# A change to a kernel

A Trainium2 kernel in raw Bass. Each change is traced through the code before it is run; then its result is given, and at the end why.

## The inputs

From the reference program:

~~~python
kernel_name = 'mk_adj_resnorm_d4_adj_256_e5f05c'
~~~

The reference program's inputs, by name, type and shape:

~~~text
x: float32 [128, 64, 256]
adj: float32 [64, 64]
L0_gnn_W1: float32 [256, 128]
L0_gnn_b1: float32 [128]
L0_gnn_W2: float32 [128, 256]
L0_gnn_b2: float32 [256]
L1_gnn_W1: float32 [512, 256]
L1_gnn_b1: float32 [512]
L1_gnn_g1: float32 [512]
L1_gnn_be1: float32 [512]
L1_gnn_W2: float32 [256, 512]
L1_gnn_b2: float32 [256]
L1_gnn_g2: float32 [256]
L1_gnn_be2: float32 [256]
L2_gnn_W_lin: float32 [256, 256]
L2_gnn_W_val: float32 [256, 256]
L2_gnn_a: float32 [4, 64]
L2_gnn_W_out: float32 [256, 256]
L2_gnn_src: int32 [512]
L2_gnn_dst: int32 [512]
L3_gnn_Wg0: float32 [256, 256]
L3_gnn_bg0: float32 [256]
L3_gnn_Wg1: float32 [256, 256]
L3_gnn_bg1: float32 [256]
L3_gnn_Wih: float32 [4, 1024, 256]
L3_gnn_Whh: float32 [4, 1024, 256]
L3_gnn_bih: float32 [4, 1024]
L3_gnn_bhh: float32 [4, 1024]
~~~

## The kernel

This version passes the check below. Parts that the changes do not touch are left out, as marked.

~~~python
from contextlib import ExitStack, contextmanager
import concourse.bass as bass
from concourse import mybir
F32 = mybir.dt.float32
BF16 = mybir.dt.bfloat16
F16 = mybir.dt.float16
I32 = mybir.dt.int32
ALU = mybir.AluOpType
ACT = mybir.ActivationFunctionType
AX = mybir.AxisListType.X
P = 128
N = 64
D = 256
# ... lines 14 to 20 left out
class Chain:
    def __init__(self, eng, sem, entries):
        self.eng, self.sem, self.entries, self.n, self.turns = eng, sem, entries, 0, 0
    def go(self, ins):
        ins.then_inc(self.sem, 1)
        self.n += 1
    def link(self, ins):
        self.go(ins)
        self.eng.wait_ge(self.sem, self.turns + self.n)
    @contextmanager
    def loop(self, count, per_turn, start=0):
        at, outer = self.n, self.turns
        self.eng.sem_inc(self.entries, 1)
        with self.eng.Fori(start, start + count) as i:
            self.turns = outer + (i - start) * per_turn
            yield i
            assert self.n - at == per_turn, (self.n - at, per_turn)
        self.n, self.turns = at + count * per_turn, outer
TABLES = dict(eye=N, not_eye=N, below=N, first=N, from_first=N, tie=N, sub=N, sup=N, same=LEVELS * N,
# ... lines 40 to 46 left out
def constant_tables():
# ... lines 48 to 50 left out
    parts = dict(eye=p == c, not_eye=p != c, below=p > c + 1, first=p == c + 1, from_first=p > c,
# ... lines 52 to 57 left out
class Mem:
    def __init__(self, nc, ctx):
        self.nc, self.ctx = nc, ctx
        self.ps = ctx.enter_context(nc.psum_tensor("ps", [P, 8 * 512], F32))
    def sb(self, name, shape, dt=F32):
        return self.ctx.enter_context(self.nc.sbuf_tensor(name, shape, dt))
    def sem(self, name):
        return self.ctx.enter_context(self.nc.semaphore(name))
def scope(nc, ctx):
    held = []
    def sb(name, shape, dt=F32):
        return ctx.enter_context(nc.sbuf_tensor(name, shape, dt))
    def sem(name):
        held.append(ctx.enter_context(nc.semaphore(name)))
        return held[-1]
# ... lines 73 to 78 left out
    sem.clear = clear
    return sb, sem
def spectral_basis(nc, m, io):
    with ExitStack() as ctx:
        sb, sem = scope(nc, ctx)
        at, width = table_slices()
        tab = sb("tab", [N, width])
        T = {k: tab[:, a:b] for k, (a, b) in at.items()}
        eye = T["eye"]
        adj2 = sb("adj2", [N, 2, N])
        ones = sb("ones", [N, P])
# ... lines 90 to 96 stand in the diff
        heads, rhos, pick = sb("heads", [N, LEVELS]), sb("rhos", [N, LEVELS]), sb("pick", [N, LEVELS, N])
        big = [sb(f"big{i}", [N, N]) for i in range(14)]
        dup = sb("dup", [N, 2 * P])
        ps = m.ps
        tables_in = sem("tables_in")
        adj_in = sem("adj_in")
        bd_zero = sem("bd_zero")
        bd_adj_in = sem("bd_adj_in")
# ... lines 105 to 113 stand in the diff
        reflectors = N - 2
        def c(i, w=1):
            return col[:, i:i + w]
        with nc.Block() as block:
            @block.sync
            def _(sp):
                sp.dma_start(tab[:, :], io["tables"]).then_inc(tables_in, 16)
                sp.dma_start(adj2[:, 0, :], io["adj"]).then_inc(adj_in, 16)
                sp.dma_start(adj2[:, 1, :], io["adj_t"]).then_inc(adj_in, 16)
                sp.wait_ge(tables_in, 16)
                sp.wait_ge(adj_in, 32)
                load_weights(m, io, sp)
                sp.wait_ge(bd_zero, 1)
                for h in range(2):
                    sp.dma_start(m.bd_adj[h * N:(h + 1) * N, h * N:(h + 1) * N], io["adj_t"]).then_inc(bd_adj_in, 16)
                sp.wait_ge(bd_adj_in, 32)
            @block.gpsimd
            def _(pool):
                pool.memset(m.bd_adj[:, :], 0.0).then_inc(bd_zero, 1)
                pool.wait_ge(tables_in, 16)
                pool.wait_ge(adj_in, 32)
                load_rows(m, io, pool)
                pool.memset(m.bd_u[:, :], 0.0).then_inc(bd_zero, 1)
                pool.memset(m.bd_ut[:, :], 0.0).then_inc(bd_zero, 1)
                pool.memset(m.bd_hat[:, :], 0.0).then_inc(bd_zero, 1)
            @block.scalar
# ... lines 140 to 148 stand in the diff
                    act.wait_ge(sq2_in, l * 2 + 2)
                    act.activation(c(59), c(58), ACT.Sqrt).then_inc(sq2_out, 1)
            @block.tensor
            def _(pe):
                pe.wait_ge(tables_in, 16)
# ... lines 154 to 171 stand in the diff
                    mm = pe.matmul(ps[0:N, 512 + l:513 + l], T["same"][:, l * N:(l + 1) * N], heads[:, l:l + 1],
                                   start=True, stop=True)
                mm.then_inc(turn_out, 1)
                with pe.Fori(0, LEVELS) as l:
                    pe.wait_ge(turn_in, l * 4 + 3)
                    pe.matmul(ps[:, 512:512 + 2 * N], ones[:, :], W4[:, 0:2 * N], start=True, stop=True)\
                        .then_inc(turn_out, 1)
                    pe.wait_ge(turn_in, l * 4 + 4)
                    pe.matmul(ps[:, 1024:1024 + 3 * N], ones[:, :], W4[:, N:4 * N], start=True, stop=True)\
                        .then_inc(turn_out, 1)
                    pe.wait_ge(turn_in, l * 4 + 5)
                    pe.sem_inc(pe_turns, 1)
                    pe.matmul(ps[0:N, 0:N], big[8][:, :], eye, start=True, stop=True)
                    pe.matmul(ps[0:N, 512:512 + N], big[9][:, :], eye, start=True, stop=True).then_inc(turn_out, 1)
                    pe.wait_ge(turn_in, l * 4 + 6)
                    pe.sem_inc(pe_turns, 1)
# ... lines 188 to 190 left out
                pe.matmul(ps[0:N, 0:N], vt[:, :], eye, start=True, stop=True).then_inc(turn_out, 1)
                pe.wait_ge(turn_in, 4 * LEVELS + 4)
                pe.matmul(ps[:, 512:512 + N], dup[:, 0:P], big[0][:, :], start=True, stop=True)
                pe.matmul(ps[:, 1024:1024 + N], dup[:, P:2 * P], mat[:, N:2 * N], start=True, stop=True)\
                    .then_inc(turn_out, 1)
            @block.vector
            def _(dve):
                ch = Chain(dve, dve_step, dve_turns)
                link, go = ch.link, ch.go
                tt, ts, stt = dve.tensor_tensor, dve.tensor_scalar, dve.scalar_tensor_tensor
                A = mat[:, 0:N]
                dve.wait_ge(tables_in, 16)
                dve.wait_ge(adj_in, 32)
                link(dve.memset(ones[:, :], 1.0))
                link(dve.memset(col[:, :], 0.0))
                link(dve.tensor_reduce(c(0), adj2[:, :, :], mybir.AxisListType.XY, ALU.add))
                link(tt(big[0][:, :], adj2[:, 0, :], eye, ALU.mult))
                link(dve.tensor_reduce(c(1), big[0][:, :], AX, ALU.add))
                link(tt(c(2), c(0), c(1), ALU.subtract))
                link(ts(c(3), c(2), 1.0, None, ALU.add))
                link(dve.tensor_copy(c(0), c(2)))
                link(ts(c(1), c(2), 0.0, None, ALU.is_gt))
                ts(c(2), c(2), 1e-30, None, ALU.max).then_inc(sqrt_in, 1)
                dve.wait_ge(sqrt_out, 1)
                link(dve.reciprocal(c(4, 2), c(4, 2)))
                link(tt(c(4), c(4), c(1), ALU.mult))
                link(tt(big[1][:, :], adj2[:, 0, :], adj2[:, 1, :], ALU.add))
                link(ts(big[2][:, :], eye, c(0), None, ALU.mult))
                link(stt(big[1][:, :], big[1][:, :], -0.5, big[2][:, :], ALU.mult, ALU.add))
                link(tt(big[3][:, :], adj2[:, 0, :], eye, ALU.add))
                for h in range(2):
                    link(ts(dup[:, h * N:(h + 1) * N], big[1][:, :], c(4), None, ALU.mult))
                link(ts(dup[:, P:P + N], big[3][:, :], c(5), None, ALU.mult))
                dve.tensor_copy(dup[:, P + N:2 * P], dup[:, P:P + N]).then_inc(turn_in, 1)
                dve.wait_ge(turn_out, 1)
                link(ts(A, ps[0:N, 0:N], c(4), None, ALU.mult))
                link(dve.tensor_copy(mat[:, N:2 * N], eye))
                link(dve.tensor_copy(mat[:, 2 * N:3 * N], eye))
                dve.wait_ge(bd_zero, 4)
                link(ts(m.bd_hat[0:N, 0:N], ps[0:N, 512:512 + N], c(5), None, ALU.mult))
# ... lines 231 to 275 stand in the diff
                link(dve.tensor_reduce(c(0), big[0][:, :], AX, ALU.add))
                link(dve.tensor_reduce(c(1), big[1][:, :], AX, ALU.add))
                link(dve.tensor_reduce(c(3), big[2][:, :], AX, ALU.add))
                link(stt(c(2), c(1), -1.0, c(1), ALU.mult, ALU.max))
                link(stt(c(3), c(3), -1.0, c(3), ALU.mult, ALU.max))
                link(tt(c(0), c(0), c(2), ALU.subtract))
                link(tt(c(0), c(0), c(3), ALU.subtract))
                link(ts(c(4), c(1), 0.0, None, ALU.is_ge))
                link(ts(c(4), c(4), 2.0, -1.0, ALU.mult, ALU.add))
                link(tt(heads[:, :], T["headcol"], c(2).broadcast_to([N, LEVELS]), ALU.mult))
                ts(signs[:, :], eye, c(4), None, ALU.mult).then_inc(turn_in, 1)
# ... lines 287 to 289 left out
                link(tt(pick[:, :, :], T["head"].rearrange("p (l n) -> p l n", n=N),
                        sgn_row[:, None, :].broadcast_to([N, LEVELS, N]), ALU.mult))
                link(tt(pick[:, :, :], T["last"].rearrange("p (l n) -> p l n", n=N), pick[:, :, :], ALU.add))
                link(dve.tensor_copy(vt[:, :], eye))
                d, rho, z, abs_z, abs_d, nd, w, zr, mass = (c(i) for i in (0, 8, 28, 29, 30, 31, 32, 33, 34))
                largest, tol, gap, top, ntop, total, hi, half, value = (c(i) for i in range(35, 44))
                neg, right, start, both, shift, mu, own, s0, s1 = (c(i) for i in range(44, 53))
                num, den, z_next, close, keep, square, root, sq2, len2 = (c(i) for i in range(53, 62))
                same, off, part, off1, pad, wts, rest, tmp, fac, inv, new, z_row, origin, tmp2 = (
                    b[:, :] for b in big[0:14])
                with ch.loop(LEVELS, LEVEL_STEPS + 9 * NEWTON) as l:
                    go(tt(W4[:, 0:N], eye, d.broadcast_to([N, N]), ALU.mult))
                    go(stt(abs_d, d, -1.0, d, ALU.mult, ALU.max))
                    go(dve.tensor_copy(rho, rhos[:, bass.ds(l, 1)]))
                    go(dve.tensor_copy(same, T["same"][:, bass.ds(l * N, N)]))
                    link(tt(tmp, pick[:, bass.ds(l, 1), :], vt[:, :], ALU.mult))
                    link(dve.tensor_reduce(z, tmp, AX, ALU.add))
                    link(stt(abs_z, z, -1.0, z, ALU.mult, ALU.max))
                    link(stt(mass, abs_z, 1.0 / ROOT2, abs_d, ALU.mult, ALU.max))
                    ts(W4[:, N:2 * N], eye, mass, None, ALU.mult).then_inc(turn_in, 1)
# ... lines 310 to 313 left out
                    go(ts(off, ps[0:N, 512:512 + N], d, None, ALU.subtract))
                    link(dve.tensor_tensor_reduce(tmp2, ps[0:N, 512 + N:512 + 2 * N], same, 1.0, 0.0,
                                                  ALU.mult, ALU.max, largest))
                    link(ts(nd, zr, ROOT2 * 2.0 ** 21, largest, ALU.mult, ALU.is_gt))
                    go(ts(W4[:, N:2 * N], eye, z, nd, ALU.mult, ALU.mult))
                    go(ts(W4[:, 2 * N:3 * N], eye, nd, None, ALU.mult))
                    link(ts(W4[:, 3 * N:4 * N], eye, w, nd, ALU.mult, ALU.mult))
                    tt(z, z, nd, ALU.mult).then_inc(turn_in, 1)
                    go(stt(tmp, off, -1.0, off, ALU.mult, ALU.max))
                    link(tt(tmp2, T["tie"], off, ALU.subtract))
                    link(stt(tmp, tmp, TIE, tmp2, ALU.is_lt, ALU.mult))
                    link(tt(off, off, tmp, ALU.add))
# ... lines 326 to 333 left out
                    link(ts(tmp, off1, 0.0, BIG, ALU.is_le, ALU.mult))
                    go(ts(tol, largest, 8 * 2.0 ** -24, None, ALU.mult))
                    link(dve.tensor_tensor_reduce(tmp2, off1, tmp, 1.0, BIG, ALU.add, ALU.min, gap))
                    go(ts(ntop, gap, BIG / 2, None, ALU.is_le))
                    link(ts(top, gap, BIG / 2, None, ALU.is_gt))
                    link(tt(total, total, top, ALU.mult))
                    link(stt(hi, gap, ntop, total, ALU.mult, ALU.add))
                    link(ts(half, hi, 0.5, None, ALU.mult))
                    link(ts(tmp, off, half, None, ALU.subtract))
                    link(dve.reciprocal(tmp2, tmp))
                    link(dve.tensor_tensor_reduce(tmp, tmp2, wts, 1.0, 0.0, ALU.mult, ALU.add, value))
# ... lines 345 to 348 left out
                    link(stt(start, right, -2.0, both, ALU.mult, ALU.add))
                    go(stt(mu, start, 1.0, half, ALU.add, ALU.mult))
                    link(ts(origin, off, shift, None, ALU.subtract))
                    link(stt(tmp, origin, 0.0, part, ALU.is_equal, ALU.mult))
                    link(dve.tensor_tensor_reduce(tmp2, wts, tmp, 1.0, 0.0, ALU.mult, ALU.add, own))
                    link(tt(rest, wts, tmp2, ALU.subtract))
                    def newton_step():
                        link(ts(tmp, origin, mu, None, ALU.subtract))
                        link(dve.reciprocal(tmp2, tmp))
                        link(stt(fac, tmp2, 1.0, rest, ALU.mult, ALU.mult, accum_out=s0))
                        link(stt(tmp, fac, 1.0, tmp2, ALU.mult, ALU.mult, accum_out=s1))
                        link(tt(s1, s1, mu, ALU.mult))
                        go(stt(num, s1, mu, own, ALU.mult, ALU.add))
                        link(stt(den, s0, 1.0, s1, ALU.add, ALU.add))
                        link(dve.reciprocal(den, den))
                        link(tt(mu, num, den, ALU.mult))
                    with ch.loop(NEWTON // NEWTON_IN_TURN, 9 * NEWTON_IN_TURN) as _:
# ... lines 366 to 368 left out
                    link(ts(tmp, origin, mu, None, ALU.subtract))
                    go(tt(rest, T["not_eye"], off, ALU.mult))
                    link(ts(tmp2, tmp, 0.0, 1e-20, ALU.is_equal, ALU.mult))
                    go(ts(part, part, nd, None, ALU.mult))
                    link(tt(rest, rest, eye, ALU.subtract))
                    link(tt(tmp, tmp, tmp2, ALU.add))
                    go(dve.reciprocal(inv, tmp))
                    go(ts(tmp2, part, -1.0, 1.0, ALU.mult, ALU.add))
                    link(dve.reciprocal(wts, rest))
                    link(tt(fac, wts, tmp, ALU.mult))
# ... lines 379 to 382 left out
                    go(ts(rest, eye, keep, None, ALU.mult))
# ... lines 384 to 403 left out
                    ts(square, square, 1e-30, None, ALU.max).then_inc(sq2_in, 1)
# ... lines 405 to 407 left out
                    stt(new, tmp, sq2, rest, ALU.mult, ALU.add).then_inc(turn_in, 1)
# ... lines 409 to 415 left out
                dve.tensor_copy(dup[:, 0:N], mat[:, N:2 * N]).then_inc(turn_in, 1)
# ... lines 417 to 430 left out
ROWS = TILES * P
# ... lines 432 to 439 left out
def row_statistics(nc, ch, m, stat, first_tile, tiles):
    ch.eng.sem_inc(ch.entries, 1)
    for t in range(tiles):
        nc.vector.bn_stats(stat[:, t, 0:6], m.X[:, bass.ds(first_tile + t, 1), :]).then_inc(ch.sem, 1)
    ch.n += tiles
    ch.eng.wait_ge(ch.sem, ch.turns + ch.n)
    ch.eng.sem_inc(ch.entries, 1)
# ... lines 447 to 451 left out
def rows_added(nc, m, ch, stat, turned, added, add):
    dve = ch.eng
    def put_together(s):
        dve.wait_ge(ch.sem, ch.turns + ch.n)
        dve.sem_inc(ch.entries, 1)
# ... lines 457 to 461 left out
    def group(g, s, previous):
        dve.wait_ge(turned, g + 1)
        add(m.X[:, bass.ds(g * G, G), :], s).then_inc(added, 1)
# ... lines 465 to 467 left out
        dve.sem_inc(ch.entries, 1)
# ... lines 469 to 472 left out
    dve.sem_inc(added, 2)
# ... lines 474 to 480 left out
def normalise(nc, m, first_tile, tiles):
    for t in range(tiles):
        u = first_tile + t
        x = m.X[:, bass.ds(u, 1), :]
        ins = nc.scalar.activation(x, x, ACT.Identity, bias=m.norm_shift[:, bass.ds(u, 1)],
                                   scale=m.norm_scale[:, bass.ds(u, 1)])
    return ins
def layer_norm(nc, m, tag, out=None):
    with ExitStack() as ctx:
        sb, sem = scope(nc, ctx)
# ... lines 491 to 495 left out
        with nc.Block() as block:
            @block.vector
            def _(dve):
# ... lines 499 to 505 left out
                if out is not None:
                    with dve.Fori(0, TILES // 2) as i:
                        x = m.X[:, bass.ds(i * 2, 1), :]
                        nc.vector.tensor_scalar(x, x, m.mv[:, bass.ds(i * 2, 1), 0], inv[:, bass.ds(i * 2, 1)],
                                                ALU.subtract, ALU.mult).then_inc(even_done, 1)
            @block.scalar
            def _(act):
                act.wait_ge(var_in, 1)
                nc.scalar.activation(root[:, :], var[:, :], ACT.Sqrt).then_inc(root_out, 1)
# ... lines 515 to 518 left out
            if out is not None:
                @block.sync
                def _(sp):
                    view = out.rearrange("(t p) d -> p t d", p=P)
                    with sp.Fori(0, TILES // 8) as i:
                        sp.wait_ge(even_done, i * 4 + 4)
                        sp.wait_ge(odd_done, i * 4 + 4)
                        sp.dma_start(view[:, bass.ds(i * 8, 8), :], m.X[:, bass.ds(i * 8, 8), :]).then_inc(stored, 16)
# ... lines 527 to 537 left out
class WeightSplit:
# ... lines 539 to 573 left out
    def slice_extremes(self, dve, n, s, carrier):
        dve.wait_ge(self.raw_in, (n + 1) * 16)
        dve.sem_inc(carrier, 1)
        dve.tensor_reduce(self.extreme[:, 0, bass.ds(n, 1)], self.slot(s), AX, ALU.max)
        dve.tensor_reduce(self.extreme[:, 1, bass.ds(n, 1)], self.slot(s), AX, ALU.min).then_inc(self.raw_used, 1)
# ... lines 579 to 584 left out
    def find_scale(self, dve, link):
# ... lines 586 to 588 left out
        dve.reciprocal(self.m.split_scale[:, :], self.largest[:, 1:2]).then_inc(self.scale_in, 1)
    def split(self, pool):
        pool.wait_ge(self.scale_in, 1)
        for n in range(SPLITS * 2):
# ... lines 593 to 600 left out
            pool.tensor_tensor(low, raw, high, ALU.subtract).then_inc(self.halves_in, 1)
            pool.wait_ge(self.halves_in, n + 1)
            pool.sem_inc(self.raw_used, 1)
# ... lines 604 to 608 left out
def two_products(nc, m, tag, first):
    ps, w = m.ps, m.weights
# ... lines 611 to 617 left out
    with ExitStack() as ctx:
        sb, sem = scope(nc, ctx)
# ... lines 620 to 626 left out
        ones = sb(f"{tag}_ones", [P, P])
# ... lines 628 to 630 left out
        ones_in, sums_out, sums_in = sem(f"{tag}_ones_in"), sem(f"{tag}_sums_out"), sem(f"{tag}_sums_in")
        step, turns = sem(f"{tag}_step"), sem(f"{tag}_turns")
        with nc.Block() as block:
            @block.gpsimd
            def _(pool):
# ... lines 636 to 639 left out
                with pool.Fori(1, GROUPS) as i:
# ... lines 641 to 643 left out
                    pool.tensor_copy(xs[:, :, :], m.X[:, bass.ds(i * G, G), :]).then_inc(xs_in, 1)
            @block.tensor
            def _(pe):
                pe.wait_ge(m.weights_in, m.weights_total)
                if not first:
                    pe.wait_ge(ones_in, 1)
                    pe.matmul(D_PS[:, 0:P], ones[:, :], m.bd_adj[:, :], start=True, stop=True).then_inc(sums_out, 1)
# ... lines 651 to 695 left out
            def _(act):
                act.wait_ge(m.weights_in, m.weights_total)
                if not first:
                    act.sem_inc(d_used, 1)
# ... lines 700 to 735 left out
            def _(dve):
                ch = Chain(dve, step, turns)
                if first:
                    dve.sem_inc(d_used, 1)
                else:
                    nc.vector.memset(ones[:, :], 1.0).then_inc(ones_in, 1)
                    dve.wait_ge(sums_out, 1)
# ... lines 743 to 753 left out
                def bias_2(i):
                    dve.wait_ge(c_out, i + 1)
                    nc.vector.tensor_tensor(mid[:, :, :], C_PS.rearrange("p (t d) -> p t d", t=G),
                                            b2[:, None, :].broadcast_to([P, G, D]), ALU.add).then_inc(mid_in, 1)
# ... lines 758 to 776 left out
def batch_normed(nc, m, io):
    ps, w, T = m.ps, m.weights, m.T
    HC = 4
# ... lines 780 to 782 left out
    with ExitStack() as ctx:
        sb, sem = scope(nc, ctx)
# ... lines 785 to 791 left out
        var, root, inv, corr, scale, mean, shift = (sb(f"l1_{k}", [P, HC + 2]) for k in
# ... lines 793 to 796 left out
        nrm_in, turned, added = (sem(f"l1_{k}") for k in ("nrm_in", "turned", "added"))
# ... lines 798 to 801 left out
        with nc.Block() as block:
            @block.gpsimd
            def _(pool):
                pool.wait_ge(normed, 1)
                pool.tensor_copy(xs[:, :, :], m.X[:, 0:G, :]).then_inc(xs_in, 1)
                with pool.Fori(1, GROUPS) as i:
                    pool.wait_ge(a_out, i)
                    pool.wait_ge(normed, i + 1)
                    pool.tensor_copy(xs[:, :, :], m.X[:, bass.ds(i * G, G), :]).then_inc(xs_in, 1)
# ... lines 811 to 815 left out
            def _(pe):
# ... lines 817 to 854 left out
                with pe.Fori(0, GROUPS // 2) as i:
                    for s in range(2):
# ... lines 857 to 862 left out
                        mm.then_inc(turned, 1)
            @block.scalar
            def _(act):
# ... lines 866 to 877 left out
                nc.scalar.activation(root[:, 0:HC], var[:, 0:HC], ACT.Sqrt).then_inc(root_out, 1)
                act.wait_ge(scales_in, 1)
                with act.Fori(0, GROUPS) as i:
                    for h in range(HC):
                        act.wait_ge(b2_out, i * HC + h + 1)
                        nc.scalar.activation(hid[:, h, :], B_PS[:, h * GR:(h + 1) * GR], ACT.Relu,
                                             bias=shift[:, h:h + 1], scale=scale[:, h:h + 1]).then_inc(hid_in, 1)
                act.wait_ge(var_in, 2)
                nc.scalar.activation(root[:, HC:], var[:, HC:], ACT.Sqrt).then_inc(root_out, 1)
# ... lines 887 to 894 left out
                with act.Fori(1, GROUPS // 2) as i:
                    for s in range(2):
                        act.wait_ge(turned, i * 2 + s - 1)
                        norm_out(i * 2 + s, s)
            @block.vector
            def _(dve):
# ... lines 901 to 904 left out
                dve.sem_inc(stats_in, HC)
                with dve.Fori(0, GROUPS // 2) as i2:
                    for s in range(2):
                        i = i2 * 2 + s
                        for h in range(HC):
                            dve.wait_ge(b_out, i * HC + h + 1)
                            dve.sem_inc(turns, 1)
# ... lines 912 to 930 left out
                dve.sem_inc(out_in, 1)
                with dve.Fori(0, GROUPS) as i:
                    dve.wait_ge(c_out, i + 1)
                    dve.sem_inc(turns, 1)
# ... lines 935 to 951 left out
def graph_attention(nc, m, io):
    ps, w = m.ps, m.weights
    def bank(k, n=1):
        return ps[:, k * 512:(k + n) * 512]
    with ExitStack() as ctx:
        sb, sem = scope(nc, ctx)
# ... lines 958 to 965 left out
        ones = sb("l2_ones", [P, P], BF16)
# ... lines 967 to 985 left out
        xs_in, turned, xt_in, q_out, v_out, xq_in, v_in, ws_in, gather_out, sum_in, leaky_in, score_out = (
            sem(f"l2_{k}") for k in ("xs_in", "turned", "xt_in", "q_out", "v_out", "xq_in", "v_in", "ws_in",
                                     "gather_out", "sum_in", "leaky_in", "score_out"))
        parts_in, dense_out, dense_in, less_max, exp_in, attn_in, turned2, w_in = (
            sem(f"l2_{k}") for k in ("parts_in", "dense_out", "dense_in", "less_max", "exp_in",
# ... lines 991 to 993 left out
        step, turns, pe_turns, pool_turns, normed = (
            sem(f"l2_{k}") for k in ("step", "turns", "pe_turns", "pool_turns", "normed"))
        nodes_in = sem("l2_nodes_in")
        def pair_edges(eng, e):
            eng.tensor_tensor(pairs[:, e, :].rearrange("p (n m) -> p n m", m=N),
                              at_node[:, 0, e, :, None].broadcast_to([P, N, N]),
                              at_node[:, 1, e, None, :].broadcast_to([P, N, N]), ALU.mult).then_inc(pairs_in, 1)
        with nc.Block() as block:
            @block.sync
            def _(sp):
                sp.dma_start(ends_i[:, :, :], io["edge_ends"]).then_inc(edges_in, 16)
                sp.dma_start(rows_i[:, :, :], io["edge_rows"]).then_inc(edges_in, 16)
                sp.dma_start(log_a[:, :], io["adj_row"].broadcast_to([P, N * N])).then_inc(adj_in, 16)
            @block.gpsimd
            def _(pool):
                pool.wait_ge(nodes_in, 1)
                pair_edges(pool, EC - 1)
                with pool.Fori(0, BLOCKS) as q:
                    with pool.Fori(0, BT) as t:
                        pool.wait_ge(turned, q * BT + t + 1)
                        pool.wait_ge(normed, q * BT + t + 1)
                        pool.tensor_copy(xs[:, :], m.X[:, bass.ds(q * BT + t, 1), :]).then_inc(xs_in, 1)
                    for k in range(CHUNKS):
                        pool.wait_ge(den_in, q * CHUNKS + k + 1)
                        pool.sem_inc(pool_turns, 1)
# ... lines 1019 to 1022 left out
                    pool.sem_inc(pool_turns, 1)
                    with pool.Fori(0, BT // 2) as i:
                        for s in range(2):
                            pool.wait_ge(y_out, q * BT + i * 2 + s + 1)
                            pool.tensor_copy(vs[s], value[:, bass.ds(i * 2 + s, 1), :]).then_inc(staged, 1)
            @block.tensor
            def _(pe):
                pe.sem_inc(turned, 1)
                pe.sem_inc(y_out, 2)
# ... lines 1032 to 1039 left out
                with pe.Fori(0, BLOCKS) as q:
                    def turn(t):
                        u = q * BT + t
                        pe.wait_ge(xs_in, u + 1)
                        pe.wait_ge(v_in, u + 1)
                        for c in range(2):
                            mm = pe.transpose(bank(0)[:, c * P:(c + 1) * P], xs[:, c * P:(c + 1) * P], w["eye"])
                        mm.then_inc(turned, 1)
# ... lines 1048 to 1092 left out
                    def turn_weights(k):
# ... lines 1094 to 1096 left out
                        pe.sem_inc(pe_turns, 1)
# ... lines 1098 to 1101 left out
                    pe.wait_ge(v_in, (q + 1) * BT + 1)
                    pe.wait_ge(parts_in, q + 1)
# ... lines 1104 to 1137 left out
            def _(act):
                act.sem_inc(v_in, 1)
                act.sem_inc(yt_in, 4)
                act.sem_inc(w_kept, 2)
                act.wait_ge(count_in, 1)
                nc.scalar.activation(log_a[:, :], log_a[:, :], ACT.Ln).then_inc(log_in, 1)
                with act.Fori(0, BLOCKS) as q:
                    def keep_turned_x(t):
                        act.wait_ge(turned, q * BT + t + 2)
                        nc.scalar.copy(xt[:, :, :], bank(0)[:, 0:D].rearrange("p (c r) -> p c r", c=2)).then_inc(xt_in, 1)
                    def keep_values(t):
                        act.wait_ge(v_out, q * BT + t + 1)
                        nc.scalar.copy(value[:, bass.ds(t, 1), :], bank(0)[:, None, D:2 * D]).then_inc(v_in, 1)
# ... lines 1151 to 1172 left out
                    def keep(k):
# ... lines 1174 to 1181 left out
                        act.sem_inc(w_kept, 1)
# ... lines 1183 to 1187 left out
                    def stage_weights(t, s):
                        act.wait_ge(y_out, q * BT + t + 1)
                        for b in range(2):
                            nc.scalar.activation(ws[s][:, :, b, :], attn[:, bass.ds(t, 1), :, :], ACT.Copy,
                                                 scale=of_batch[:, b:b + 1]).then_inc(ws_in, 1)
                    def keep_sums_turned(t, s):
                        act.wait_ge(y_out, q * BT + t + 3)
                        for h in range(2):
                            half = slice(h * N, (h + 1) * N)
                            src = bank(2 * s)[half, :].rearrange("p (c h r) -> p c h r", c=2, h=2)
                            nc.scalar.copy(yt[s][half, :, :], src[:, :, h, :]).then_inc(yt_in, 1)
# ... lines 1199 to 1208 left out
            def _(dve):
                ch = Chain(dve, step, turns)
                link = ch.link
                tt, ts, stt = nc.vector.tensor_tensor, nc.vector.tensor_scalar, nc.vector.scalar_tensor_tensor
                dve.sem_inc(dense_in, 2)
                dve.sem_inc(turned2, 2)
                dve.sem_inc(added, 2)
                nc.vector.memset(ones[:, :], 1.0).then_inc(ones_in, 1)
# ... lines 1217 to 1222 left out
                dve.sem_inc(nodes_in, 1)
# ... lines 1224 to 1239 left out
                stt(log_a[:, :], ps[:, :], 1.0, log_a[:, :], ALU.max, ALU.mult).then_inc(count_in, 1)
# ... lines 1241 to 1246 left out
                with ch.loop(BLOCKS, EC + 4 + CHUNKS * (soften + finish) + BT * (tile_steps + query_steps)) as q:
# ... lines 1248 to 1259 left out
                    dve.sem_inc(turns, 1)
# ... lines 1261 to 1269 left out
                    nc.vector.tensor_copy(part[2][:, :, :], score[:, :, :]).then_inc(parts_in, 1)
                    def less_maximum(k):
# ... lines 1272 to 1282 left out
                        tt(x, x, top[:, :, None].broadcast_to([P, NODES, N]), ALU.subtract).then_inc(less_max, 1)
                        dve.wait_ge(less_max, v + 1)
                    def normalise(k):
# ... lines 1286 to 1292 left out
                        nc.vector.reciprocal(den, den).then_inc(den_in, 1)
# ... lines 1294 to 1314 left out
def skip_lstms(nc, m, io):
    ps, T = m.ps, m.T
    with ExitStack() as ctx:
        sb, sem = scope(nc, ctx)
        wx = [sb(f"wx{s}", [P, 8 * D]) for s in range(2)]
        wh = sb("wh", [P, 8 * D])
        scale = sb("lstm_scale", [P, 2])
# ... lines 1322 to 1358 left out
        with nc.Block() as block:
# ... lines 1360 to 1377 left out
            def _(pe):
                for p in range(1, SKIPS + 1):
# ... lines 1380 to 1388 left out
                    def from_rows(i, t, c, order):
                        nodes = slice(t, t + (nw - 1) * p + 1, p)
                        for q in order:
                            bank, col = gate_bank(c, q), q * D + c * P
# ... lines 1393 to 1402 left out
                    def from_state(t, c, order, last):
                        for q in order:
                            col = q * D + c * P
# ... lines 1406 to 1425 left out
            def _(act):
                act.sem_inc(gates_free, 2)
                act.wait_ge(bias_sum, 1)
                for p in range(1, SKIPS + 1):
                    nb, nw, C, n = shape(p)
                    with act.Fori(0, n) as i:
                        for t, c, order, u, g in each_unit(p):
                            unit = units[p - 1] + i * (2 * p) + u
                            act.wait_ge(state_in_primed, unit + 1)
                            for j, q in enumerate(order):
                                act.wait_ge(gates_out, gates[p - 1] + i * (8 * p - 2) + g + j + 1)
                                ins = nc.scalar.activation(
# ... lines 1438 to 1440 left out
                                    scale=scale[:, min(p, 2) - 1:min(p, 2)])
                                ins.then_inc(gates_in, 1)
                            act.wait_ge(gates_in, gates[p - 1] + i * (8 * p - 2) + g + len(order))
                            act.sem_inc(gates_free, 1)
# ... lines 1445 to 1447 left out
            def _(dve):
                tt = nc.vector.tensor_tensor
                dve.wait_ge(bias_in, 32)
                dve.sem_inc(state_in_primed, 2)
# ... lines 1452 to 1456 left out
                for p in range(1, SKIPS + 1):
                    nb, nw, C, n = shape(p)
                    with ch.loop(n // alternate(p), (4 * (p - 1) + 4 * p) * alternate(p)) as turn:
                        for s, (t, c, order, u, g) in [(s, x) for s in range(alternate(p)) for x in each_unit(p)]:
# ... lines 1461 to 1479 left out
                            tt(low, h, high, ALU.subtract).then_inc(state_in, 1)
                            dve.wait_ge(state_in, unit + 1)
                            dve.sem_inc(state_in_primed, 1)
            @block.gpsimd
            def _(pool):
                pool.sem_inc(kept, 2)
                for p in range(1, SKIPS + 1):
                    nb, nw, C, n = shape(p)
                    def keep(i, slot):
                        pool.wait_ge(state_in, units[p - 1] + (i + 1) * (2 * p))
                        pool.sem_inc(pool_turns, 1)
# ... lines 1491 to 1503 left out
def turn_and_add(nc, m):
    ps, T = m.ps, m.T
    O_PS = [ps[:, 0:1024], ps[:, 1024:2048]]
    with ExitStack() as ctx:
        sb, sem = scope(nc, ctx)
        fixed = [sb(f"turn_fixed{s}", [P, 2, GR]) for s in range(2)]
        stat = sb("turn_stat", [P, 2, G, 8])
        fixed_in, turned, added, step, turns, pool_turns = (
            sem(f"turn_{k}") for k in ("fixed_in", "turned", "added", "step", "turns", "pool_turns"))
        with nc.Block() as block:
            @block.gpsimd
            def _(pool):
# ... lines 1516 to 1524 left out
                with pool.Fori(1, GROUPS // 2) as i:
                    for s in range(2):
                        pool.wait_ge(turned, i * 2 + s - 1)
                        pool.sem_inc(pool_turns, 1)
                        join(i * 2 + s, s)
            @block.tensor
            def _(pe):
                with pe.Fori(0, GROUPS // 2) as i:
                    for s in range(2):
# ... lines 1534 to 1539 left out
                        mm.then_inc(turned, 1)
# ... lines 1541 to 1547 left out
def program(nc, io, out):
    with ExitStack() as ctx:
# ... lines 1550 to 1564 left out
        with ExitStack() as inner:
            m.T = inner.enter_context(nc.sbuf_tensor("T1", [P, 2, ROWS], F32))
# ... lines 1567 to 1570 left out
        with ExitStack() as inner:
            m.T = inner.enter_context(nc.sbuf_tensor("T3", [P, 2, ROWS], F32))
# ... lines 1573 to 1580 left out
def kernel(**inputs):
# ... lines 1582 to 1623 left out
    io["largest"] = nc.dram_tensor("largest", (P, 1), F32, kind="Internal").ap()
# ... lines 1625 to 1627 left out
~~~

## The check

Each version is built for the chip and then run in the instruction-level simulator with its race detector on. The run must end, and the outputs must be finite and agree with the reference within bounds. A version can fail by a data race, a semaphore race, a deadlock, NaN or inf, wrong values, a read of memory that it has not written, or a refusal by the build. The simulator fills memory that was never written with NaN and refuses most reads of bytes that still belong to an earlier tile.

## Change 1, to the kernel above

~~~diff
--- before.py
+++ after.py
@@ -90,7 +90,11 @@
         mat = sb("mat", [N, 3 * N])
         signs = sb("signs", [N, N])
         col = sb("col", [N, 64])
-        row = sb("row", [1, 6 * N])
+        row_half, row_u, row_q, row_tmp = (sb(f"row_{k}", [1, N]) for k in ("half", "u", "q", "tmp"))
+        row_scaled = [sb(f"row_scaled{s}", [1, N]) for s in range(2)]
+        row_dot = sb("row_dot", [1, 1])
+        vecs = sb("vecs", [N, N - 2])
+        tails = sb("tails", [N, N - 2, 2])
         vt = sb("vt", [N, N])
         sgn_row = sb("sgn_row", [N, N])
         W4 = sb("W4", [N, 4 * N])
@@ -105,9 +109,11 @@
         dve_step = sem("eig_dve_step")
         sqrt_in, sqrt_out = sem("sqrt_in"), sem("sqrt_out")
         turn_in, turn_out = sem("turn_in"), sem("turn_out")
-        parts_in, square_out, sums_out = sem("parts_in"), sem("square_out"), sem("sums_out")
-        v_in, prods_out = sem("v_in"), sem("prods_out")
-        rows_in, update_out = sem("rows_in"), sem("update_out")
+        tail_in, square_out, pair_out, x_row_out, half_in = (
+            sem(k) for k in ("tail_in", "square_out", "pair_out", "x_row_out", "half_in"))
+        v_in, a_in, a_v_out, minus_in = sem("v_in"), sem("a_in"), sem("a_v_out"), sem("minus_in")
+        scaled_in, rows_in, update_out = sem("scaled_in"), sem("rows_in"), sem("update_out")
+        q_v_out, q_row_in, q_update_out, q_in = (sem(k) for k in ("q_v_out", "q_row_in", "q_update_out", "q_in"))
         sq2_in, sq2_out = sem("sq2_in"), sem("sq2_out")
         pe_turns = sem("pe_turns")
         dve_turns = sem("dve_turns")
@@ -140,9 +146,16 @@
             def _(act):
                 act.wait_ge(sqrt_in, 1)
                 act.activation(c(4, 2), c(2, 2), ACT.Sqrt).then_inc(sqrt_out, 1)
-                with act.Fori(0, reflectors) as k:
+                for k in range(reflectors):
                     act.wait_ge(square_out, k + 1)
-                    act.activation(c(7), ps[0:N, 1536:1537], ACT.Sqrt).then_inc(sqrt_out, 1)
+                    act.activation(c(7), ps[0:N, 0:1], ACT.Sqrt).then_inc(sqrt_out, 1)
+                    act.wait_ge(x_row_out, k + 1)
+                    act.activation(row_half[:, :], ps[0:1, 512:512 + N], ACT.Copy, scale=0.5).then_inc(half_in, 1)
+                    act.wait_ge(minus_in, k + 1)
+                    act.activation(row_scaled[k % 2][:, :], row_half[:, :], ACT.Copy, scale=col[0:1, 24:25])\
+                        .then_inc(scaled_in, 1)
+                    act.wait_ge(q_v_out, k + 1)
+                    act.activation(row_q[:, :], ps[0:1, 1536:1536 + N], ACT.Copy).then_inc(q_row_in, 1)
                 with act.Fori(0, LEVELS) as l:
                     act.wait_ge(sq2_in, l * 2 + 1)
                     act.activation(c(59), c(58), ACT.Sqrt).then_inc(sq2_out, 1)
@@ -154,18 +167,32 @@
                 pe.wait_ge(turn_in, 1)
                 pe.matmul(ps[:, 0:N], dup[:, 0:P], eye, start=True, stop=True)
                 pe.matmul(ps[:, 512:512 + N], dup[:, P:2 * P], eye, start=True, stop=True).then_inc(turn_out, 1)
-                with pe.Fori(0, reflectors) as k:
-                    pe.wait_ge(parts_in, k + 1)
-                    pe.matmul(ps[:, 1536:1537], ones[:, :], c(10), start=True, stop=True).then_inc(square_out, 1)
-                    pe.matmul(ps[:, 0:2], ones[:, :], c(11, 2), start=True, stop=True).then_inc(sums_out, 1)
+                def q_update(k):
+                    pe.wait_ge(q_row_in, k + 1)
+                    pe.matmul(ps[0:N, 2560:2560 + N], row_scaled[k % 2][:, :], row_q[:, :], start=True, stop=True)\
+                        .then_inc(q_update_out, 1)
+                for k in range(reflectors):
+                    pe.wait_ge(tail_in, k + 1)
+                    pe.matmul(ps[0:N, 0:1], tails[:, k, 0:1].broadcast_to([N, N]), tails[:, k, 0:1], start=True, stop=True)\
+                        .then_inc(square_out, 1)
+                    pe.matmul(ps[0:N, 3072:3074], tails[:, k, 0:1].broadcast_to([N, N]), tails[:, k, :],
+                              start=True, stop=True).then_inc(pair_out, 1)
+                    pe.matmul(ps[0:1, 512:512 + N], tails[:, k, 0:1], eye, start=True, stop=True).then_inc(x_row_out, 1)
+                    if k:
+                        q_update(k - 1)
+                    pe.wait_ge(a_in, k + 1)
                     pe.wait_ge(v_in, k + 1)
-                    pe.sem_inc(pe_turns, 1)
-                    pe.matmul(ps[0:1, 512:512 + 3 * N], c(13), mat[:, :], start=True, stop=True).then_inc(prods_out, 1)
+                    pe.matmul(ps[0:1, 1024:1024 + N], vecs[:, k:k + 1], mat[:, 0:N], start=True, stop=True)\
+                        .then_inc(a_v_out, 1)
+                    pe.wait_ge(scaled_in, k + 1)
                     pe.wait_ge(rows_in, k + 1)
-                    pe.sem_inc(pe_turns, 1)
-                    pe.matmul(ps[0:N, 1024:1024 + 2 * N], row[:, 0:N], row[:, N:3 * N], start=True, stop=False)
-                    pe.matmul(ps[0:N, 1024:1024 + N], row[:, N:2 * N], row[:, 0:N], start=False, stop=True)\
+                    pe.matmul(ps[0:N, 2048:2048 + N], row_scaled[k % 2][:, :], row_u[:, :], start=True, stop=False)
+                    pe.matmul(ps[0:N, 2048:2048 + N], row_u[:, :], row_scaled[k % 2][:, :], start=False, stop=True)\
                         .then_inc(update_out, 1)
+                    pe.wait_ge(q_in, k + 1)
+                    pe.matmul(ps[0:1, 1536:1536 + N], vecs[:, k:k + 1], mat[:, N:2 * N], start=True, stop=True)\
+                        .then_inc(q_v_out, 1)
+                q_update(reflectors - 1)
                 pe.wait_ge(turn_in, 2)
                 pe.matmul(ps[0:N, 0:N], ones[:, 0:N], signs[:, :], start=True, stop=True)
                 for l in range(LEVELS):
@@ -231,45 +258,52 @@
                 link(dve.tensor_copy(m.root_deg2[0:N, :], c(5)))
                 link(dve.tensor_copy(m.root_deg2[N:P, :], c(5)))
                 link(ts(m.bd_hat[N:P, N:P], ps[N:P, 512:512 + N], m.root_deg2[N:P, :], None, ALU.mult))
-                alpha, below_sq = ps[0:N, 0:1], ps[0:N, 1:2]
-                x, v, tau, some, none, sign = c(9), c(13), c(14), c(16), c(17), c(18)
-                size, length, diff, inv_beta, inv_diff, factor = c(19), c(20), c(21), c(22), c(23), c(24)
-                row_v, row_w, row_q, row_p = (row[:, i * N:(i + 1) * N] for i in range(4))
+                square, alpha = ps[0:N, 3072:3073], ps[0:N, 3073:3074]
+                half_sign, some, least, signed, size, gamma, inverse, minus = (c(i) for i in range(17, 25))
+                link(dve.tensor_copy(tails[:, :, 1], T["first"][:, 0:reflectors]))
                 def reflect(k):
-                    below, first = T["below"][:, bass.ds(k, 1)], T["first"][:, bass.ds(k, 1)]
-                    from_first = T["from_first"][:, bass.ds(k, 1)]
-                    a_k = A[:, bass.ds(k, 1)]
-                    stt(c(10), a_k, from_first, a_k, ALU.mult, ALU.mult)
-                    tt(c(11), a_k, first, ALU.mult)
-                    stt(c(12), a_k, below, a_k, ALU.mult, ALU.mult).then_inc(parts_in, 1)
-                    go(tt(x, a_k, below, ALU.mult))
-                    dve.wait_ge(sums_out, k + 1)
-                    go(ts(some, below_sq, 0.0, None, ALU.is_gt))
-                    go(ts(none, below_sq, 0.0, None, ALU.is_le))
-                    go(ts(sign, alpha, 0.0, 2.0, ALU.is_ge, ALU.mult))
-                    link(ts(size, alpha, -1.0, None, ALU.mult))
-                    go(ts(sign, sign, -1.0, None, ALU.add))
-                    go(tt(size, size, alpha, ALU.max))
+                    e_k, mask = T["first"][:, k:k + 1], T["from_first"][:, k:k + 1]
+                    update = ps[0:N, 2048:2048 + N]
+                    if k == 0:
+                        tt(tails[:, k, 0:1], A[:, k:k + 1], mask, ALU.mult).then_inc(tail_in, 1)
+                        dve.sem_inc(a_in, 1)
+                    else:
+                        dve.wait_ge(update_out, k)
+                        stt(tails[:, k, 0:1], update[:, k:k + 1], A[:, k:k + 1], mask, ALU.add, ALU.mult).then_inc(tail_in, 1)
+                        tt(A, A, update, ALU.add).then_inc(a_in, 1)
+                    dve.wait_ge(pair_out, k + 1)
+                    link(ts(half_sign, alpha, 0.0, -0.5, ALU.is_ge, ALU.add))
+                    go(ts(signed, e_k, half_sign, 2.0, ALU.mult, ALU.mult))
+                    go(ts(size, alpha, half_sign, 2.0, ALU.mult, ALU.mult))
+                    go(ts(least, square, 1e-30, None, ALU.max))
+                    link(ts(some, square, 1e-28, None, ALU.is_gt))
                     dve.wait_ge(sqrt_out, k + 2)
-                    link(tt(length, c(7), none, ALU.add))
-                    link(stt(diff, length, size, sign, ALU.add, ALU.mult))
-                    link(nc.vector.reciprocal(c(22, 2), c(20, 2)))
-                    stt(v, x, inv_diff, first, ALU.mult, ALU.add).then_inc(v_in, 1)
-                    link(stt(tau, inv_beta, sign, diff, ALU.mult, ALU.mult))
-                    link(tt(tau, tau, some, ALU.mult))
-                    link(ts(factor, tau, tau, -0.5, ALU.mult, ALU.mult))
-                    dve.wait_ge(prods_out, k + 1)
-                    link(dve.tensor_copy(row_v, ps[0:1, 512 + 2 * N:512 + 3 * N]))
-                    go(ts(row_p, ps[0:1, 512:512 + N], tau[0:1, :], None, ALU.mult))
-                    go(ts(row_q, ps[0:1, 512 + N:512 + 2 * N], tau[0:1, :], None, ALU.mult))
-                    link(dve.tensor_tensor_reduce(row[:, 4 * N:5 * N], ps[0:1, 512:512 + N], row_v, factor[0:1, :],
-                                                  0.0, ALU.mult, ALU.add, row[:, 5 * N:5 * N + 1]))
-                    stt(row_w, row_v, row[:, 5 * N:5 * N + 1], row_p, ALU.mult, ALU.add).then_inc(rows_in, 1)
-                    dve.wait_ge(update_out, k + 1)
-                    link(tt(mat[:, 0:2 * N], mat[:, 0:2 * N], ps[0:N, 1024:1024 + 2 * N], ALU.subtract))
-                with ch.loop(reflectors // 2, 2 * 18) as i:
-                    reflect(i * 2)
-                    reflect(i * 2 + 1)
+                    stt(vecs[:, k:k + 1], signed, c(7), tails[:, k, 0:1], ALU.mult, ALU.add).then_inc(v_in, 1)
+                    link(stt(gamma, size, c(7), least, ALU.mult, ALU.add))
+                    link(dve.reciprocal(inverse, gamma))
+                    dve.wait_ge(half_in, k + 1)
+                    link(stt(row_half[:, k + 1:k + 2], half_sign[0:1, :], col[0:1, 7:8], row_half[:, k + 1:k + 2],
+                             ALU.mult, ALU.add))
+                    ts(minus, inverse, some, -2.0, ALU.mult, ALU.mult).then_inc(minus_in, 1)
+                    dve.wait_ge(minus_in, k + 1)
+                    dve.wait_ge(a_v_out, k + 1)
+                    link(dve.tensor_tensor_reduce(row_tmp[:, :], ps[0:1, 1024:1024 + N], row_half[:, :], minus[0:1, :],
+                                                  0.0, ALU.mult, ALU.add, row_dot[:, :]))
+                    stt(row_u[:, :], row_half[:, :], row_dot[:, :], ps[0:1, 1024:1024 + N], ALU.mult, ALU.add)\
+                        .then_inc(rows_in, 1)
+                    q_done(k - 1)
+                def q_done(k):
+                    if k < 0:
+                        dve.sem_inc(q_in, 1)
+                        return
+                    dve.wait_ge(q_update_out, k + 1)
+                    tt(mat[:, N:2 * N], mat[:, N:2 * N], ps[0:N, 2560:2560 + N], ALU.add).then_inc(q_in, 1)
+                for k in range(reflectors):
+                    reflect(k)
+                dve.wait_ge(update_out, reflectors)
+                link(tt(A, A, ps[0:N, 2048:2048 + N], ALU.add))
+                q_done(reflectors - 1)
+                dve.wait_ge(q_in, reflectors + 1)
                 link(tt(big[0][:, :], A, eye, ALU.mult))
                 link(tt(big[1][:, :], A, T["sub"], ALU.mult))
                 link(tt(big[2][:, :], A, T["sup"], ALU.mult))
~~~

### Trace

1. The diff, hunk by hunk.
- Buffers: `row` goes; `row_half`, `row_u`, `row_q`, `row_tmp`, `row_scaled[2]`, `row_dot`, `vecs` [64,62] and `tails` [64,62,2] come.
- Semaphores: 7 are replaced by 16.
- ScalarE: per k, Sqrt from bank 0, half copy from bank 1, scaled copy, q copy from bank 3; the loop is unrolled.
- TensorE: banks 0 (square), 6 (pair), 1 (x row), 2 (a_v), 4 (update), 3 (q_v), 5 (q update).
- VectorE: new `reflect`, `q_done`, tail work; columns 17 to 24 of `col`; the `ch.loop` goes.

2. Space and names. `row` took 1536 bytes per partition. The new tensors take 1024 + 512 + 4 + 248 + 496 bytes, a growth under 1 KiB before padding. The scope gains nine semaphores. No printed later line of `spectral_basis` reads `row`, `tau` or `sums_out`; lines 287 to 289 and others are left out.

3. Algebra. Does the new form give the same reflection? With x = `tails[:,k,0]`, the pair matmul gives square = x·x and alpha = x[k+1], since `tails[:, :, 1]` holds `first`. `half_sign` is 0.5 or -0.5. `signed` is sign·e, `size` is |alpha|, so v = x + sign·norm·e and gamma = |alpha|·norm + square = v·v/2. `minus` = -2·some/gamma. `row_half` becomes v/2 after element k+1 gets half_sign·norm, and `row_scaled` = -v/gamma. `row_dot` = -(vAv)/gamma, so `row_u` = vA - v(vAv)/(2 gamma). The two accumulated outer products equal HAH - A, and `tt(A, A, update, ALU.add)` adds them. Q gets -(v/gamma)(vQ), also added; the old code applied H from the same side. The signs agree.

4. Zero tail. If square is 0, `least` is 1e-30, gamma is at least 1e-30, its reciprocal is 1e30, and `some` = 0 makes `minus` zero. Nothing infinite arises. At k = 61, `k + 1` = 62 lies within 64 columns.

5. First trip, k = 0. `tails[:,:,1]` is linked, and A was linked. VectorE posts tail_in = 1 and a_in = 1. TensorE posts square_out, pair_out and x_row_out at 1, and skips `q_update`. ScalarE's Sqrt raises sqrt_out to 2, which VectorE waits for as `k + 2`. half_in = 1 follows. v_in = 1 lets a_v run; minus_in = 1 lets the scaling run; rows_in and scaled_in = 1 let the update run. `q_done(-1)` posts q_in = 1, q_v runs, and ScalarE copies `row_q`. No wait lacks its increment.

6. Middle trip, k = 10. Can TensorE's early `q_update(9)` cycle with VectorE? It needs q_row_in 10, from ScalarE's trip 9, which needs q_v_out 10, which needs q_in 10, posted by `q_done(8)` at the end of VectorE's trip 9. That needs q_update_out 9, issued in TensorE's trip 9 before a_v. All lie earlier, so no cycle forms. `q_done(9)` in trip 10 then finds q_update_out 10.

7. Last trip. At k = 61, `q_update(reflectors - 1)` runs after the loop, q_update_out reaches 62, and q_in reaches 1 + 62 = 63 = `reflectors + 1`. update_out reaches 62 for the last A addition. The counts close.

8. Is c(7) overwritten early? Sqrt of trip k+1 waits `square_out, k + 2`. Its matmul needs tail_in k+2, which VectorE issues only after update_out k+1. That follows minus_in and scaled_in, which come after the linked `gamma` and `row_half` reads; the `vecs` read is covered by v_in. Column 24 is rewritten only after scaled_in has reached TensorE and update_out has come back.

9. Are the row buffers reused safely? `row_half` is rewritten after x_row_out k+1, behind the previous rows_in and scaled_in. `row_q` of trip k waits q_v_out k+1, which TensorE issues only after q_in k+1; that follows q_update_out k, the reader's end. `row_scaled[k % 2]` is rewritten two trips on; its late reader `q_update(k)` sits in trip k+1, and `q_done(k)` consumed its signal that trip.

10. PSUM banks. The Trainium skill's PSUM page says two engines in one bank and quadrant collide even at different columns. Bank 0: ScalarE's read ends with sqrt_out, which VectorE awaits before the next tail_in. Bank 1: the read ends with half_in, awaited by VectorE. Bank 2: reads end with rows_in. Bank 3: the read ends with q_row_in, awaited before the next q_v. Bank 4: both VectorE reads precede a_in, which TensorE awaits. Bank 5: the read ends with q_in k+1, awaited before `q_update(k)`. Bank 6: reads precede `some`'s link, and the next write needs a later tail_in. Splitting square (bank 0) from pair (bank 6) keeps ScalarE and VectorE apart.

11. Accumulation. Bank 4's first matmul has start=True and the second start=False over the same columns, with no other group there. The PSUM page's rule for a chain is met.

12. VectorE hazards on its own queue. The Vector page warns that the DRAIN after every VectorE op does not make a same-engine read-after-write safe. `tails` is read for `vecs` after pair_out, which followed tail_in. A written with a_in is reread after update_out, which follows TensorE's a_in wait. `signed`, `size` and `least` are covered by `some`'s link, which waits for the full count. `minus` has its own wait, and `row_dot` is linked. `tt(A, ...)` after the tails read of A is a write after a read in queue order; its output is awaited through TensorE.

13. Removed `pe.sem_inc(pe_turns, 1)` lines. Do the fresh stationary operands lose a guard? Waits are now constants directly before matmuls, like `pe.wait_ge(turn_in, 1)` before the freshly written `dup`. A wait precedes its matmul in the stream, so the operand is complete.

14. Semaphores. a_in and q_in mix one `sem_inc` with instruction increments, all from VectorE. The second a_in increment follows update_out 1, behind TensorE's first a_in wait; the second q_in increment follows q_update_out 1, behind the first q_in wait. No wait has two candidate increments.

15. Operands. Each VectorE instruction takes at most one PSUM tensor. The step-0 broadcast of `tails[:, k, 0:1]` as stationary operand is a single free-dim pattern of 64 columns; the fp32 K = 1 outer products match the old form. ACT.Copy with a pointer scale occurs in `stage_weights`.

16. Weighing. No fault was found. The riskiest new access is `row_scaled` and `row_q` in the delayed `q_update`, closed by q_row_in and by q_in before the next q_v. The remaining doubt is the broadcast stationary operand and the left-out lines. The forecast is a pass.

Verdict before the run: it passes the check (chance of passing: 84 in 100).

### Result

The version failed with a data race.

~~~text
RaceCondition: Single-core race (core 0)
WRITE(mat) without proper synchronization with prior op READ(mat) which is DVE instruction #43, but this WRITE is only synchronized with DVE instructions through #42.
Prior Instruction I-1674 : DVE TensorScalarPtr wait:S[update_out]>=1 out=[dt.float32@tails_set+2:[[124, 64], [1, 1]]] in=[dt.float32@ps_set+2049:[[4096, 64], [1, 1]], dt.float32@mat_set+1:[[192, 64], [1, 1]], dt.float32@tab_set+257:[[1670, 64], [1, 1]]] op0=AluOpType.add reverse0=False op1=AluOpType.mult reverse1=False apply_transpose=False is_tensor_scalar_addr=False is_scalar_tensor_tensor=True is_tensor_tensor_scan=False negate_second_output=False  update:S[tail_in]++1
Current Instruction I-1675 : DVE TensorTensor out=[dt.float32@mat_set:[[192, 64], [1, 64]]] in=[dt.float32@mat_set:[[192, 64], [1, 64]], dt.float32@ps_set+2048:[[4096, 64], [1, 64]]] op=AluOpType.add  update:S[a_in]++1
~~~

## Trying a fix

The prior operation, DVE #43, is the `stt` that forms `tails[:, 1, 0:1]`: it reads one column of `mat` at offset 1, so k = 1, and raises `tail_in`. The current one is `tt(A, A, update, ALU.add)`, which rewrites all 64 columns of A and raises `a_in`. It directly follows the `stt` and waits on nothing, so VectorE is synchronized only through #42. The change's `else` branch set this off; step 12 wrongly accepted queue order for this write after a read. Every trip from k = 1 to 61 repeats the pair. A repair can make the write wait for the read's completion. The `stt` already raises `tail_in` to k + 1, so waiting for it just before `tt` suffices and leaves TensorE's early start intact. No second unguarded pair was found in `reflect` or `q_done`.

~~~diff
--- before.py
+++ after.py
@@ -271,4 +271,5 @@
                         dve.wait_ge(update_out, k)
                         stt(tails[:, k, 0:1], update[:, k:k + 1], A[:, k:k + 1], mask, ALU.add, ALU.mult).then_inc(tail_in, 1)
+                        dve.wait_ge(tail_in, k + 1)
                         tt(A, A, update, ALU.add).then_inc(a_in, 1)
                     dve.wait_ge(pair_out, k + 1)
~~~

The wait completes the column read before A is rewritten, in every trip. `tail_in` is then exactly k + 1, and its next increment comes later on VectorE, behind this wait, so neither a deadlock nor a semaphore race arises. No count or buffer changes. The final A addition already follows `update_out`, whose chain covers the earlier accesses. What remains is a second fault that the early stop hid, in the delayed Q update, the broadcast stationary operand or the numerics. Chance of passing: 82 in 100.

The patched version passed the check.

The run confirms that waiting for `tail_in` before the in-place add closes the reported race and that no second fault that the check can find was hidden behind it. The patch cures the fault: the add now starts after the column read has finished. It gives up only the chance of those two VectorE instructions overlapping. TensorE's early start and the delayed Q update stay, and no other place needed mending for the check.

## Why change 1 failed

The deciding rule comes from the message: for this checker, queue order alone does not order a write after a read on VectorE; here the writer needs a wait or an explicit drain that covers the read. Before the change, `dve.wait_ge(update_out, k + 1)` stood ahead of the in-place update, and its chain ran through TensorE's wait on `parts_in`.

Chip harm is not settled, and no chip run is shown. The Trainium skill's VectorE page measures stale reads after writes and says that an instruction that is not held starts earlier.

The trace in hindsight. Step 12 went wrong. It reached the exact pair and closed it with "`tt(A, ...)` after the tails read of A is a write after a read in queue order; its output is awaited through TensorE." The wait it names concerns the output of the add, not the earlier read. Step 16's forecast of a pass rests on this.

The printed code showed the gap: `.then_inc(tail_in, 1)` stands directly before `tt(A, A, update, ALU.add)`, with no VectorE wait between. In the kernel before the change, the `go(tt(x, ...))` reader of `a_k` was covered by later links, and the readers before it through `parts_in`.

Step 10's statement on bank 4 holds: both reads stand at or before the instruction that raises `a_in`, and TensorE awaits `tail_in` as well. The trace named no second fault, and the patched version showed none.

To carry over: when a change overwrites a buffer that an earlier instruction on the same engine reads, check that an explicit drain or a wait on that engine, direct or through another engine's chain, covers the reader's own increment or that of a later compute instruction on its engine, as `parts_in` did for the readers without one; queue order did not satisfy this checker for the in-place add here.
